# A change to a kernel

A Trainium2 kernel in raw Bass. Each change is traced through the code before it is run; then its result is given, and at the end why.

## The inputs

From the reference program:

~~~python
kernel_name = 'mk_seq_preln_d1_jaxref_r8_f1b352'
~~~

The reference program's inputs, by name, type and shape:

~~~text
L0_attn_x: float32 [8, 512, 128]
L0_attn_g: float32 [1]
L0_attn_uv_w: float32 [640, 128]
L0_attn_gamma: float32 [2, 128]
L0_attn_beta: float32 [2, 128]
L0_attn_w_rel: float32 [255]
L0_attn_o_w: float32 [128, 256]
L0_attn_res_scale: float32 [128]
L0_ffn_gamma: float32 [128]
L0_ffn_beta: float32 [128]
L0_ffn_Wr: float32 [128, 8]
L0_ffn_br: float32 [8]
L0_ffn_W1: float32 [8, 128, 512]
L0_ffn_b1: float32 [8, 512]
L0_ffn_W2: float32 [8, 512, 128]
L0_ffn_b2: float32 [8, 128]
~~~

## The kernel

This version passes the check below. Parts that the changes do not touch are left out, as marked.

~~~python
import concourse.bass as bass
from concourse import mybir
from contextlib import ExitStack
BATCH, L, D, S, E = 8, 512, 128, 128, 256
NE, F, TOPK = 8, 512, 2
P = 128
T = L // P
NT = BATCH * T
ROWS = BATCH * L
REGION = ROWS + P
SLOTS = NE * REGION + P
NSLOT = 16
FIRST, OLD = 5, 6
NA = FIRST * L * TOPK // P - (NE - 1)
NB1 = (OLD * L * TOPK - NA * P + NE * (P - 1)) // P
NBLK = ROWS * TOPK // P + NE - 1
NB = NBLK - NA
RW = D + 2
NOWHERE = ROWS * TOPK + 808
EPS = 1e-5
POOL0, ROPE, SOFT, TOP, POS = 22, 3, 7, 3, 6
TABA, TAIL_AT, TABB = 16, 2, 21
HALF = S // 2
PARTS = ((0, 0), (0, 1), (1, 0))
XN_AT, ROUTER_AT, EXP_AT, PREFIX_AT, COUNT_AT = 3, 5, 7, 8, 10
SCATTER_AT, TAILS_AT, ADD_AT = 11, 29, 61
WROW = F + D + T
def build_layer(nc, x, g, uv_w, gamma, beta, w_rel, o_w, res_scale, ffn_gamma, ffn_beta,
                Wr, br, W1, b1, W2, b2, rope_cos, rope_sin, out):
    f32, f32r, u32, i32 = mybir.dt.float32, mybir.dt.float32r, mybir.dt.uint32, mybir.dt.int32
    ALU = mybir.AluOpType
    ACT = mybir.ActivationFunctionType
    AX = mybir.AxisListType.X
    slots = nc.dram_tensor("slots", [SLOTS, RW], f32).ap()
    y2 = nc.dram_tensor("y2", [ROWS * TOPK, D], f32).ap()
    w_long = nc.dram_tensor("w_long", [1, 2 * L - 1], f32).ap()
    NREL = w_rel.shape[1]
    ctx = ExitStack()
    with ctx:
        def sb(name, shape, dt=f32):
            return ctx.enter_context(nc.sbuf_tensor(name, shape, dt))
        def sem(name):
            return ctx.enter_context(nc.semaphore(name))
        def ps(name, shape):
            return ctx.enter_context(nc.psum_tensor(name, shape, f32))
        B_xT, B_m = ps("B_xT", [P, 512]), ps("B_m", [P, 512])
        B_uv, B_S, B_o = ps("B_uv", [P, 1024]), ps("B_S", [P, 2, 512]), ps("B_o", [P, 1024])
        B_T = (B_xT[:, 0:P], B_S[:, 0, 0:P])
# ... lines 49 to 52 left out
        ones = sb("ones", [P, P])
        before = sb("before", [P, P])
# ... lines 55 to 64 left out
        ow_raw = sb("ow_raw", [P, E])
        uvT = sb("uvT", [P, 2, 5 * P], f32r)
        owT = sb("owT", [P, 2, D])
        G = sb("G", [P, 2, 7 * P], f32r)
        ident_r = sb("ident_r", [P, P], f32r)
        gb = sb("gb", [P, 2, 2])
        g_half = sb("g_half", [P, 2])
        g_col = sb("g_col", [P, 1])
        cosT = sb("cosT", [P, L])
        sinT = sb("sinT", [P, L])
# ... lines 75 to 86 left out
        acc = sb("acc", [P, NT, D])
# ... lines 88 to 100 left out
        res = sb("res", [P, T, D])
        xT = sb("xT", [P, 2, 2, L], f32r)
        th_u = sb("th_u", [P, 1024])
        th_b = sb("th_b", [P, L])
        th_v = sb("th_v", [P, 1024])
        u2 = sb("u2", [P, 2, 1024])
        v2 = sb("v2", [P, 2, T, E])
        base2 = sb("base2", [P, L])
        gbase = sb("gbase", [P, 2, L])
        gswap = sb("gswap", [P, 2, L])
        t1 = sb("t1", [P, 2, L])
        w_row = th_u[0:1, 0:2 * L - 1]
        t2 = sb("t2", [P, 2, L])
        qk = sb("qk", [P, 2, L])
        s_rel = sb("s_rel", [P, 2, L])
        w_skew = s_rel[:, :, :].rearrange("p k l -> p (k l)")[:, 0:7 * P]
        K = sb("K", [P, T, L])
        go = sb("go", [P, 2, L])
        x1 = sb("x1", [P, T, D])
        st2 = sb("st2", [P, T, 6])
        mv2 = sb("mv2", [P, T, 2])
        pw2 = sb("pw2", [P, 2, T])
        rs2 = sb("rs2", [P, 2, T])
        sc2 = sb("sc2", [P, T])
        mr2 = sb("mr2", [P, T])
        rows = sb("rows", [P, 2, TOPK, T, RW])
        xnT = sb("xnT", [P, L])
        lg = sb("lg", [P, T, NE + 8])
        lm = sb("lm", [P, T, NE + TOPK])
        ex = sb("ex", [P, T, NE + TOPK])
        sm = sb("sm", [P, T])
        ri = sb("ri", [P, T])
        i8 = sb("i8", [P, T, 8], u32)
# ... lines 134 to 172 left out
        yb = u2[:, :, :].rearrange("p q l -> p (q l)").rearrange("p (n d) -> p n d", n=NSLOT)
        fin = [x_all[:, b * T * TOPK:(b + 1) * T * TOPK, :].rearrange("p (t k) d -> p t k d", k=TOPK) for b in range(4)]
        fin += [w.rearrange("p k l -> p (k l)").rearrange("p (t k d) -> p t k d", t=T, k=TOPK)
                for w in (gbase[:, :, :], gswap[:, :, :])]
        fin += [v2[:, q, :, :].rearrange("p t (k d) -> p t k d", k=TOPK) for q in range(2)]
        s_dve0, s_act0 = sem("setup_dve_step"), sem("table_loaded")
        s_ld_uvw, s_ld_b1, s_ld_small, s_ld_skew = sem("uvw_loaded"), sem("b1_loaded"), sem("small_loaded"), sem("skew_loaded")
        s_w_row, s_ld_rope, s_ld_rep, s_ld_w1 = sem("bias_row_filled"), sem("rope_loaded"), sem("rep_loaded"), sem("w1_loaded")
        s_ld_w2, s_ld_b2 = sem("w2_loaded"), sem("b2_loaded")
        s_ld_affine = sem("ffn_affine_loaded")
        s_pool0 = sem("pool_constants")
        s_wT_ps, s_wT = sem("weights_transposed_psum"), sem("weights_transposed")
        s_gh = sem("g_half_ready")
        s_b1_ps, s_b1 = sem("b1T_ps"), sem("b1T_step")
        s_c_ps, s_c_rows, s_d_ps, s_d = sem("c_rows_ps"), sem("c_rows_ready"), sem("d_ps"), sem("d_ready")
        x_loaded = sem("x_loaded")
        ln1_step, ln1_var, ln1_rstd = sem("ln1_step"), sem("ln1_var"), sem("ln1_rstd")
        mr1_ready, rg_ready, xs_ready, z_ready, res_step = sem("mr1_ready"), sem("rg_ready"), sem("xs_ready"), sem("z_ready"), sem("res_step")
        xT_ps, xT_ready, xT_split = sem("xT_ps"), sem("xT_ready"), sem("xT_split")
        proj_ps, tanh_done, silu_done = sem("proj_ps"), sem("tanh_done"), sem("silu_done")
        scaled, rope_step = sem("base_scaled"), sem("rope_step")
        s_ps, k_step = sem("scores_ps"), sem("k_step")
        av_ps, gated, ow_ps, x1_ready = sem("av_ps"), sem("gated"), sem("ow_ps"), sem("x1_ready")
        ln2_step, ln2_var, ln2_rstd = sem("ln2_step"), sem("ln2_var"), sem("ln2_rstd")
        sc2_ready, xs2_ready, acc_ready = sem("sc2_ready"), sem("xs2_ready"), sem("acc_ready")
        xn_copied = sem("xn_copied")
        xnT_ps, xnT_ready, logit_ps = sem("xnT_ps"), sem("xnT_ready"), sem("logit_ps")
        soft_step, exp_done = sem("softmax_step"), sem("exp_done")
        top_step, prefix_ps, pos_step = sem("top_step"), sem("prefix_ps"), sem("pos_step")
        scattered = (sem("scattered_even"), sem("scattered_odd"))
# ... lines 203 to 219 left out
        def after(eng, s, value):
            if not isinstance(value, int) or value > 0:
                eng.wait_ge(s, value)
        def tok(b):
            return bass.ds(b * T, T)
        def apart(eng):
            eng.sem_inc(takes_wait[eng.engine], 1)
        def pipeline(eng):
            def at(t):
                return [b if 0 <= b < BATCH else None for b in (t + 2, t + 1, t, t - 1)] + [t]
            for t in range(-2, BATCH):
                yield at(t)
        def loads_of(n):
            return 16 * (n // NSLOT + 1)
        def puts_below(k, end):
            return 16 * len(range(k, end, NSLOT))
# ... lines 236 to 244 left out
        def _(sp):
            def load_x(b):
                if b > 0:
                    sp.wait_ge(x_loaded, 16 * b)
                sp.dma_start(x_all[:, b * T:(b + 1) * T, :],
                             x[b, :, :].rearrange("(t p) d -> p t d", p=P)).then_inc(x_loaded, 16)
# ... lines 251 to 254 left out
            sp.wait_ge(s_w_row, 1)
            sp.dma_start(w_long, w_row[:, :]).then_inc(s_ld_skew, 16)
            sp.dma_start(cosT[:, :], rope_cos).then_inc(s_ld_rope, 16)
            sp.dma_start(sinT[:, :], rope_sin).then_inc(s_ld_rope, 16)
            sp.wait_ge(s_ld_skew, 32)
            sp.dma_start(w_skew[:, :], bass.AP(tensor=w_long.tensor, offset=0,
                                               ap=[[1, P], [1, 7 * P]])).then_inc(s_ld_skew, 16)
            for rep, vector in ((res_rep, res_scale), (br_rep, br)):
                sp.dma_start(rep[:, :], vector.partition_broadcast(P)).then_inc(s_ld_rep, 16)
            load_x(2)
# ... lines 265 to 267 left out
                load_x(b)
            sp.wait_ge(s_pool0, POOL0)
            sp.dma_start(slots[NE * REGION:SLOTS, :], zrow[:, :]).then_inc(dump_zeroed, 16)
            def load_block(n):
                k = n % NSLOT
                row = sp.value_load(row_tab[0:1, n:n + 1], min_val=0, max_val=SLOTS - P)
                sp.dma_start(xb[:, k, :], slots[bass.ds(row, P), :]).then_inc(blk_loaded[k], 16)
# ... lines 275 to 277 left out
            for n in range(NBLK):
                if n >= NSLOT:
                    sp.wait_ge(y_ready, n - NSLOT + 1)
                    sp.wait_ge(blk_stored[n % NSLOT], 16 * (n // NSLOT))
                if n == TAILS_AT:
                    sp.wait_ge(tabB_step, TAIL_AT)
                    zero_tails(sp, range(NE))
                if n == NA:
# ... lines 286 to 312 left out
        def _(pool):
# ... lines 314 to 364 left out
            def scatter_tile(b, q, c):
                if c == 0:
                    pool.wait_ge(pos_step, POS * (b + 1))
                    pool.wait_ge(soft_step, SOFT * (b + 1))
                    pool.wait_ge(xn_copied, b + 1)
                pool.indirect_dma_start(
                    out=slots, out_offset=bass.IndirectOffsetOnAxis(ap=pos[:, q % 2, c:c + 1], axis=0),
                    in_=rows[:, q % 2, c // T, c % T, :], in_offset=None).then_inc(scattered[b % 2], 16)
# ... lines 373 to 405 left out
        def _(act):
            act.dma_start(w_row[:, 0:NREL], w_rel).then_inc(s_ld_skew, 16)
            act.dma_start(ow_raw[:, :], o_w).then_inc(s_ld_uvw, 16)
            with nc.allow_non_contiguous_dma(reason="512 words, once"):
                for n, w in enumerate((gamma, beta)):
                    act.dma_start(gb[:, n, :], w.rearrange("k s -> s k")).then_inc(s_ld_small, 16)
                act.dma_start(g_col[:, :], g.partition_broadcast(P)).then_inc(s_ld_small, 16)
# ... lines 413 to 416 left out
            act.dma_start(W2s[:, :].rearrange("p (e c d) -> p e c d", e=NE, c=T),
                          W2.rearrange("e (c p) d -> p e c d", p=P)).then_inc(s_ld_w2, 16)
            act.wait_ge(s_pool0, POOL0)
            nc.scalar.activation(xnT[:, 0:1], ones[:, 0:1], ACT.Tanh).then_inc(s_act0, 1)
            def evac_xT(b, q):
                act.wait_ge(xT_ps, b + 1)
                after(act, proj_ps, 3 * b - 3)
                nc.scalar.activation(xT[:, q % 2, 0, :], B_xT[:, :], ACT.Copy).then_inc(xT_ready, 1)
            def tanh(b, n):
                th, ps = ((th_b, B_xT), (th_u, B_uv), (th_v, B_uv))[n]
                act.wait_ge(proj_ps, 3 * b + n + 1)
                after(act, silu_done, 3 * b + n - 2)
                nc.scalar.activation(th[:, :], ps[:, :], ACT.Tanh, scale=0.5).then_inc(tanh_done, 1)
            def evac_xnT(b):
                act.wait_ge(xnT_ps, b + 1)
                after(act, logit_ps, b)
                after(act, s_ld_affine, 0 if b else 32)
                nc.scalar.activation(xnT[:, :], B_m[:, :], ACT.Identity, bias=fb_col[:, :],
                                     scale=fg_col[:, :]).then_inc(xnT_ready, 1)
            def exps(b):
                act.wait_ge(soft_step, SOFT * b + 3)
                nc.scalar.activation(ex[:, :, :], lm[:, :, :], ACT.Exp).then_inc(exp_done, 1)
            def tile_affine(outs, ins, scale, bias):
                for t in range(T):
                    last = nc.scalar.activation(outs(t), ins(t), ACT.Identity, bias=bias[:, t:t + 1],
                                                scale=scale[:, t:t + 1])
                return last
# ... lines 444 to 449 left out
            def first_norm(b, q):
                act.wait_ge(mr1_ready, b + 1)
                after(act, res_step, 2 * b - 2)
                apart(act)
                tile_affine(lambda t: z[:, q % 2, t, :], lambda t: x_all[:, bass.ds(b * T + t, 1), :].rearrange("p a d -> p (a d)"),
                            rs1[:, 0, :], mr1).then_inc(z_ready, 1)
            def squares(b, j):
                act.wait_ge(s_ps, 4 * b + j + 1)
                after(act, k_step, 8 * b + 2 * j - 2)
                nc.scalar.activation(s_rel[:, j % 2, :], B_S[:, j % 2, :], ACT.Relu).then_inc(k_step, 1)
                if j == 0:
                    after(act, av_ps, b)
                act.wait_ge(k_step, 8 * b + 2 * j + 1)
                nc.scalar.activation(K[:, j, :], s_rel[:, j % 2, :], ACT.Square).then_inc(k_step, 1)
            def scale_base(b):
                act.wait_ge(s_gh, 1)
                act.wait_ge(silu_done, 3 * b + 1)
                after(act, rope_step, ROPE * b - 1)
                for k in range(2):
                    nc.scalar.activation(gbase[:, k, :], base2[:, :], ACT.Identity, bias=gb[:, 1, k:k + 1],
                                         scale=g_half[:, k:k + 1]).then_inc(scaled, 1)
            def swap_base(b, lo, hi):
                act.wait_ge(scaled, 4 * b + 2)
                nc.scalar.activation(gswap[lo:lo + HALF, :, :], gbase[hi:hi + HALF, :, :], ACT.Copy).then_inc(scaled, 1)
            def residual_of_ffn(b):
                act.wait_ge(sc2_ready, b + 1)
                tile_affine(lambda t: acc[:, bass.ds(b * T + t, 1), :].rearrange("p a d -> p (a d)"),
                            lambda t: x1[:, t, :], sc2, mr2).then_inc(acc_ready, 1)
            def evac_d(h):
                act.wait_ge(s_d_ps, h + 1)
                nc.scalar.activation(d_b1[:, 4 * h:4 * h + 4, 0:D], B_m[:, :].rearrange("p (e d) -> p e d", d=D),
                                     ACT.Copy).then_inc(s_d, 1)
            def copy_rows(b, q):
                act.wait_ge(xs2_ready, b + 1)
                nc.scalar.activation(rows[:, q % 2, 1, :, 0:D], rows[:, q % 2, 0, :, 0:D], ACT.Copy).then_inc(xn_copied, 1)
            def weights_of(n):
                if n == 0:
                    act.wait_ge(tabA_step, TABA)
# ... lines 488 to 494 left out
            def block_input(n):
                act.wait_ge(xbT_ps, n + 1)
                after(act, h_ps, n - 1)
                nc.scalar.activation(xbT[:, n % 2, :], B_T[n % 2], ACT.Identity, bias=fb_col[:, :],
                                     scale=fg_col[:, :]).then_inc(xbT_ready, 1)
# ... lines 500 to 502 left out
                                     scale=xb[:, n % NSLOT, D + 1:D + 2]).then_inc(y_ready, 1)
            for n, p, a, r, q in pipeline(act):
                if p is not None:
                    tanh(p, 0)
                if a is not None:
                    squares(a, 0)
                    squares(a, 1)
                if p is not None:
                    scale_base(p)
                if a is not None:
                    squares(a, 2)
                    squares(a, 3)
                if p is not None and a is None:
                    act.wait_ge(s_ld_skew, 32)
                if p is not None:
                    tanh(p, 1)
                    swap_base(p, 0, HALF)
                    swap_base(p, HALF, 0)
                if a == 0:
                    evac_d(0)
                    evac_d(1)
                if r is not None:
                    evac_xnT(r)
                if n is not None:
                    scaled_x(n)
                if r is not None:
                    residual_of_ffn(r)
                if a == BATCH - 1:
                    weights_of(0)
                if n is not None:
                    evac_xT(n, q)
                if r is not None:
                    exps(r)
                    copy_rows(r, q + 1)
                if p is not None:
                    tanh(p, 2)
                if n is not None:
                    first_norm(n, q)
            block_input(0)
            weights_of(1)
            block_input(1)
            for n in range(NBLK + 2):
# ... lines 545 to 549 left out
                    block_input(n + 2)
                if n == XN_AT:
                    evac_xnT(BATCH - 1)
                    residual_of_ffn(BATCH - 1)
                if n == EXP_AT:
                    exps(BATCH - 1)
                    copy_rows(BATCH - 1, BATCH - 1)
            for k in range(NSLOT):
                act.wait_ge(blk_stored[k], puts_below(k, NBLK))
            for h in range(2):
# ... lines 560 to 566 left out
        def _(te):
# ... lines 568 to 577 left out
            te.wait_ge(s_wT, 2)
            def bias_window():
                te.wait_ge(s_ld_skew, 48)
                for s in range(7):
                    d = 6 - s
                    last = nc.tensor.matmul(B_o[:, s * P:(s + 1) * P], w_skew[:, d * P:(d + 1) * P], flip[:, :],
                                            start=True, stop=True)
                last.then_inc(s_wT_ps, 1)
# ... lines 586 to 631 left out
            def scores(b):
                te.wait_ge(rope_step, ROPE * (b + 1))
                for j in range(T):
                    if not isinstance(b, int) or 4 * b + j >= 2:
                        te.wait_ge(k_step, 8 * b + 2 * j - 3)
                    nc.tensor.matmul(B_S[:, j % 2, :], qk[:, 1, j * P:(j + 1) * P], qk[:, 0, :],
                                     start=True, stop=False)
                    for part in range(2):
                        last = nc.tensor.matmul(B_S[:, j % 2, :], ident_r[:, :], G[:, part, (3 - j) * P:(3 - j) * P + L],
                                                start=False, stop=(part == 1))
                    last.then_inc(s_ps, 1)
            def attend(b, q, tiles):
                if 0 in tiles:
# ... lines 645 to 783 left out
        def _(dve):
            def chain(s, total, b):
                count = [0]
                def link(ins, wait=True):
                    count[0] += 1
                    assert count[0] <= total
                    ins.then_inc(s, 1)
                    if wait:
                        dve.wait_ge(s, total * b + count[0])
                return link
# ... lines 794 to 797 left out
            cp(before_r[:, :], before[:, :])
            ts(selcum[:, :], ones[:, 0:NE], 0.0, None, ALU.mult).then_inc(s_dve0, 1)
            dve.wait_ge(s_ld_skew, 16)
            cp(w_row[:, NREL:], w_row[:, NREL - 1:NREL].broadcast_to([1, 2 * L - 1 - NREL])).then_inc(s_w_row, 1)
            def small_weights():
                dve.wait_ge(s_ld_small, 16 * 4)
                ts(g_half[:, :], gb[:, 0, :], 0.5, None, ALU.mult).then_inc(s_gh, 1)
            def weights():
                dve.wait_ge(s_wT_ps, 1)
                cp(uvT[:, 0, :], B_uv[:, 0:640]).then_inc(s_wT, 1)
# ... lines 808 to 821 left out
            def bias_window():
                dve.wait_ge(s_wT_ps, 2)
                cp(ident_r[:, :], ident[:, :])
                cp(G[:, 0, :], B_o[:, 0:7 * P]).then_inc(s_wT, 1)
                dve.wait_ge(s_wT, 3)
                tt(G[:, 1, :], B_o[:, 0:7 * P], G[:, 0, :].bitcast(f32), ALU.subtract).then_inc(s_wT, 1)
            def ln1_stats(b):
                link = chain(ln1_step, 3, b)
                dve.wait_ge(x_loaded, 16 * b + 16)
# ... lines 831 to 848 left out
            def xT_rest(b, q):
                dve.wait_ge(xT_ready, b + 1)
                tt(xT[:, q % 2, 1, :], B_xT[:, :], xT[:, q % 2, 0, :].bitcast(f32), ALU.subtract).then_inc(xT_split, 1)
            def silu(b, n, q):
                dve.wait_ge(tanh_done, 3 * b + n + 1)
                if n == 0:
                    after(dve, scaled, 4 * b)
                if n == 1:
                    after(dve, gated, b - 1)
                if n == 2:
                    after(dve, av_ps, b - 1)
                o, th, ps = ((base2[:, :], th_b, B_xT), (u2[:, q % 2, :], th_u, B_uv),
                             (v2[:, q % 2, :, :].rearrange("p t e -> p (t e)"), th_v, B_uv))[n]
                stt(o, th[:, :], 1.0, ps[:, :], ALU.add, ALU.mult).then_inc(silu_done, 1)
            both = [P, 2, L]
            def rope_cos(b):
                dve.wait_ge(s_ld_rope, 32)
                dve.wait_ge(scaled, 4 * b + 2)
                after(dve, rope_step, ROPE * b)
                tt(t1[:, :, :], gbase[:, :, :], cosT[:, :].unsqueeze(1).broadcast_to(both),
                   ALU.mult).then_inc(rope_step, 1)
            def rope_sin(b):
                after(dve, rope_step, ROPE * b)
                dve.wait_ge(scaled, 4 * b + 4)
                tt(t2[:, :, :], gswap[:, :, :], sinT[:, :].unsqueeze(1).broadcast_to(both),
                   ALU.mult).then_inc(rope_step, 1)
            def rope_sum(b):
                dve.wait_ge(rope_step, ROPE * b + 2)
                after(dve, s_ps, 4 * b)
                tt(qk[:, :, :], t1[:, :, :], t2[:, :, :], ALU.add).then_inc(rope_step, 1)
            def gate(b, q):
                dve.wait_ge(av_ps, b + 1)
                after(dve, ow_ps, b)
                tt(go[:, :, :], B_o[:, :].rearrange("p (c l) -> p c l", c=2),
                   u2[:, q % 2, :].rearrange("p (c l) -> p c l", c=2), ALU.mult).then_inc(gated, 1)
            def ln2_stats(b):
                link = chain(ln2_step, 2, b)
                dve.wait_ge(ow_ps, b + 1)
                dve.wait_ge(res_step, 2 * b + 2)
                after(dve, acc_ready, b)
                stt(x1[:, :, :], B_o[:, 0:T * D].rearrange("p (t d) -> p t d", t=T), 1.0 / (4 * S), res[:, :, :],
                    ALU.mult, ALU.add).then_inc(x1_ready, 1)
                dve.wait_ge(x1_ready, b + 1)
                for t in range(T):
                    last = nc.vector.bn_stats(st2[:, t, :], x1[:, t, :])
                link(last)
                apart(dve)
                for t in range(T):
# ... lines 897 to 899 left out
                ts(pw2[:, 1, :], mv2[:, :, 1], 1.0 + EPS, EPS * EPS, ALU.mult, ALU.add).then_inc(ln2_var, 1)
            def ln2_apply(b, q):
                dve.wait_ge(ln2_rstd, b + 1)
                ts(sc2[:, :], rs2[:, 0, :], 1.0, None, ALU.add)
                stt(mr2[:, :], mv2[:, :, 0], -1.0, rs2[:, 0, :], ALU.mult, ALU.mult).then_inc(sc2_ready, 1)
                after(dve, scattered[b % 2], 16 * TOPK * T * (b // 2))
                for t in range(T):
                    last = ts(rows[:, q % 2, 0, t, 0:D], x1[:, t, :], mv2[:, t, 0:1], rs2[:, 1, t:t + 1],
                              ALU.subtract, ALU.mult)
                last.then_inc(xs2_ready, 1)
            def logits(b):
# ... lines 911 to 922 left out
                return link
            def softmax(b, q, link):
                dve.wait_ge(exp_done, b + 1)
                link(red(sm[:, :], ex[:, :, 0:NE], AX, ALU.add))
                link(nc.vector.reciprocal(ri[:, :], sm[:, :]))
                link(tt(rows[:, q % 2, :, :, D + 1:D + 2].rearrange("p k t a -> p t (k a)"), ex[:, :, NE:NE + TOPK],
                        ri[:, :].unsqueeze(2).broadcast_to([P, T, TOPK]), ALU.mult), wait=False)
# ... lines 930 to 981 left out
                def link(ins):
                    count[0] += 1
                    ins.then_inc(seg_known, 1)
                    dve.wait_ge(seg_known, count[0])
# ... lines 986 to 1050 left out
            def add_choice(i):
                b, k = i // TOPK, i % TOPK
                a = acc[:, b * T:(b + 1) * T, :]
                if i == 0:
                    dve.wait_ge(acc_ready, BATCH)
                if k == 0:
                    dve.wait_ge(fin_loaded[b], 16)
                else:
# ... lines 1059 to 1061 left out
            dve.wait_ge(s_pool0, POOL0)
            first_table, rest = table_a(), segments()
            for n, p, a, r, q in pipeline(dve):
                if p is not None:
                    silu(p, 0, q + 1)
                if n is not None:
                    ln1_stats(n)
                if n is not None and p is None:
                    small_weights()
                if r is not None:
                    ln2_apply(r, q + 1)
                if a == BATCH - 2:
# ... lines 1074 to 1079 left out
                    next(rest)
                if p is not None:
                    rope_cos(p)
                if p is not None and a is None:
                    silu(p, 1, q + 1)
                if n is not None:
                    ln1_apply(n)
                if n is not None and p is None:
                    weights()
                if p is not None and a is not None:
                    silu(p, 1, q + 1)
                if p is not None:
                    rope_sin(p)
                if p is not None and a is None:
# ... lines 1094 to 1108 left out
                    top(r)
                if a == BATCH - 1:
                    hidden_relu(0)
                if r is not None:
                    softmax(r, q + 1, link)
                if n is not None or a == BATCH - 2:
                    if a is not None:
                        gate(a, q)
                if p is not None:
                    silu(p, 2, q + 1)
                if a is not None:
                    ln2_stats(a)
                if r is not None:
                    positions(r, q + 1)
            table = table_b()
            for n in range(NBLK + 2):
# ... lines 1125 to 1152 left out
_INS = ["L0_attn_x", "L0_attn_g", "L0_attn_uv_w", "L0_attn_gamma", "L0_attn_beta", "L0_attn_w_rel",
# ... lines 1154 to 1161 left out
def kernel(**inputs):
# ... lines 1163 to 1169 left out
    args = [nc.dram_tensor(name, a.shape, mybir.dt.from_np(a.dtype), kind="ExternalInput").ap()
            for name, a in arrays.items()]
    out = nc.dram_tensor("out", (BATCH, L, D), mybir.dt.float32, kind="ExternalOutput").ap()
# ... lines 1173 to 1176 left out
~~~

## The check

Each version is built for the chip and then run in the instruction-level simulator with its race detector on. The run must end, and the outputs must be finite and agree with the reference within bounds. A version can fail by a data race, a semaphore race, a deadlock, NaN or inf, wrong values, a read of memory that it has not written, or a refusal by the build. The simulator fills memory that was never written with NaN and refuses most reads of bytes that still belong to an earlier tile. The race detector takes semaphore waits and drains, with what follows from them, as order. Queue order serves between TensorE's matmuls and transposes, except in the row-tile case below; on another engine it does not order a compute instruction's write after an earlier compute instruction's read, whatever the distance. It also counts as data races, when nothing orders them, two engines on one PSUM bank and 32-partition quadrant, reads included; two matmuls from different row tiles of one tiling mode into one bank and quadrant; and two Pool instructions in which different Q7 cores both read or both write the same 16 partitions, the cores being counted from each operand's start partition. A wait on an engine's compute instruction covers its earlier compute instructions. Most reads of SBUF or PSUM bytes last written under another tensor's name are refused, padding included.

## Change 1, to the kernel above

~~~diff
--- before.py
+++ after.py
@@ -18,12 +18,12 @@
 RW = D + 2
 NOWHERE = ROWS * TOPK + 808
 EPS = 1e-5
-POOL0, ROPE, SOFT, TOP, POS = 22, 3, 7, 3, 6
+POOL0, ROPE, SOFT, TOP, POS = 22, 4, 10, 3, 6
 TABA, TAIL_AT, TABB = 16, 2, 21
 HALF = S // 2
 PARTS = ((0, 0), (0, 1), (1, 0))
 XN_AT, ROUTER_AT, EXP_AT, PREFIX_AT, COUNT_AT = 3, 5, 7, 8, 10
-SCATTER_AT, TAILS_AT, ADD_AT = 11, 29, 61
+SCATTER_AT, TAILS_AT, ADD_AT, RES_AT = 11, 29, 61, 4
 WROW = F + D + T
 def build_layer(nc, x, g, uv_w, gamma, beta, w_rel, o_w, res_scale, ffn_gamma, ffn_beta,
                 Wr, br, W1, b1, W2, b2, rope_cos, rope_sin, out):
@@ -33,7 +33,7 @@
     AX = mybir.AxisListType.X
     slots = nc.dram_tensor("slots", [SLOTS, RW], f32).ap()
     y2 = nc.dram_tensor("y2", [ROWS * TOPK, D], f32).ap()
-    w_long = nc.dram_tensor("w_long", [1, 2 * L - 1], f32).ap()
+    w_long = nc.dram_tensor("w_long", [1, 3 * P], f32).ap()
     NREL = w_rel.shape[1]
     ctx = ExitStack()
     with ctx:
@@ -65,10 +65,10 @@
         ow_raw = sb("ow_raw", [P, E])
         uvT = sb("uvT", [P, 2, 5 * P], f32r)
         owT = sb("owT", [P, 2, D])
-        G = sb("G", [P, 2, 7 * P], f32r)
+        G = sb("G", [P, 2, 2 * P], f32r)
+        w_last = sb("w_last", [P, 1])
         ident_r = sb("ident_r", [P, P], f32r)
         gb = sb("gb", [P, 2, 2])
-        g_half = sb("g_half", [P, 2])
         g_col = sb("g_col", [P, 1])
         cosT = sb("cosT", [P, L])
         sinT = sb("sinT", [P, L])
@@ -101,32 +101,31 @@
         res = sb("res", [P, T, D])
         xT = sb("xT", [P, 2, 2, L], f32r)
         th_u = sb("th_u", [P, 1024])
-        th_b = sb("th_b", [P, L])
         th_v = sb("th_v", [P, 1024])
         u2 = sb("u2", [P, 2, 1024])
         v2 = sb("v2", [P, 2, T, E])
         base2 = sb("base2", [P, L])
         gbase = sb("gbase", [P, 2, L])
-        gswap = sb("gswap", [P, 2, L])
         t1 = sb("t1", [P, 2, L])
-        w_row = th_u[0:1, 0:2 * L - 1]
+        w_row = th_u[0:1, 0:3 * P]
         t2 = sb("t2", [P, 2, L])
         qk = sb("qk", [P, 2, L])
         s_rel = sb("s_rel", [P, 2, L])
-        w_skew = s_rel[:, :, :].rearrange("p k l -> p (k l)")[:, 0:7 * P]
+        w_skew = s_rel[:, :, :].rearrange("p k l -> p (k l)")[:, 0:2 * P]
         K = sb("K", [P, T, L])
         go = sb("go", [P, 2, L])
-        x1 = sb("x1", [P, T, D])
         st2 = sb("st2", [P, T, 6])
         mv2 = sb("mv2", [P, T, 2])
         pw2 = sb("pw2", [P, 2, T])
         rs2 = sb("rs2", [P, 2, T])
-        sc2 = sb("sc2", [P, T])
-        mr2 = sb("mr2", [P, T])
+        sc2 = sb("sc2", [P, NT])
+        mr2 = sb("mr2", [P, NT])
         rows = sb("rows", [P, 2, TOPK, T, RW])
         xnT = sb("xnT", [P, L])
         lg = sb("lg", [P, T, NE + 8])
         lm = sb("lm", [P, T, NE + TOPK])
+        th = sb("th", [P, T, NE + TOPK])
+        em = sb("em", [P, T, NE + TOPK])
         ex = sb("ex", [P, T, NE + TOPK])
         sm = sb("sm", [P, T])
         ri = sb("ri", [P, T])
@@ -173,29 +172,28 @@
         yb = u2[:, :, :].rearrange("p q l -> p (q l)").rearrange("p (n d) -> p n d", n=NSLOT)
         fin = [x_all[:, b * T * TOPK:(b + 1) * T * TOPK, :].rearrange("p (t k) d -> p t k d", k=TOPK) for b in range(4)]
         fin += [w.rearrange("p k l -> p (k l)").rearrange("p (t k d) -> p t k d", t=T, k=TOPK)
-                for w in (gbase[:, :, :], gswap[:, :, :])]
+                for w in (gbase[:, :, :], th_v[:, :].rearrange("p (k l) -> p k l", k=2))]
         fin += [v2[:, q, :, :].rearrange("p t (k d) -> p t k d", k=TOPK) for q in range(2)]
         s_dve0, s_act0 = sem("setup_dve_step"), sem("table_loaded")
         s_ld_uvw, s_ld_b1, s_ld_small, s_ld_skew = sem("uvw_loaded"), sem("b1_loaded"), sem("small_loaded"), sem("skew_loaded")
         s_w_row, s_ld_rope, s_ld_rep, s_ld_w1 = sem("bias_row_filled"), sem("rope_loaded"), sem("rep_loaded"), sem("w1_loaded")
         s_ld_w2, s_ld_b2 = sem("w2_loaded"), sem("b2_loaded")
-        s_ld_affine = sem("ffn_affine_loaded")
+        s_ld_affine, s_ld_last = sem("ffn_affine_loaded"), sem("last_bias_loaded")
         s_pool0 = sem("pool_constants")
         s_wT_ps, s_wT = sem("weights_transposed_psum"), sem("weights_transposed")
-        s_gh = sem("g_half_ready")
         s_b1_ps, s_b1 = sem("b1T_ps"), sem("b1T_step")
         s_c_ps, s_c_rows, s_d_ps, s_d = sem("c_rows_ps"), sem("c_rows_ready"), sem("d_ps"), sem("d_ready")
         x_loaded = sem("x_loaded")
         ln1_step, ln1_var, ln1_rstd = sem("ln1_step"), sem("ln1_var"), sem("ln1_rstd")
         mr1_ready, rg_ready, xs_ready, z_ready, res_step = sem("mr1_ready"), sem("rg_ready"), sem("xs_ready"), sem("z_ready"), sem("res_step")
         xT_ps, xT_ready, xT_split = sem("xT_ps"), sem("xT_ready"), sem("xT_split")
-        proj_ps, tanh_done, silu_done = sem("proj_ps"), sem("tanh_done"), sem("silu_done")
+        proj_ps, silu_done = sem("proj_ps"), sem("silu_done")
         scaled, rope_step = sem("base_scaled"), sem("rope_step")
         s_ps, k_step = sem("scores_ps"), sem("k_step")
         av_ps, gated, ow_ps, x1_ready = sem("av_ps"), sem("gated"), sem("ow_ps"), sem("x1_ready")
         ln2_step, ln2_var, ln2_rstd = sem("ln2_step"), sem("ln2_var"), sem("ln2_rstd")
         sc2_ready, xs2_ready, acc_ready = sem("sc2_ready"), sem("xs2_ready"), sem("acc_ready")
-        xn_copied = sem("xn_copied")
+        xn_copied = (sem("xn_copied_even"), sem("xn_copied_odd"))
         xnT_ps, xnT_ready, logit_ps = sem("xnT_ps"), sem("xnT_ready"), sem("logit_ps")
         soft_step, exp_done = sem("softmax_step"), sem("exp_done")
         top_step, prefix_ps, pos_step = sem("top_step"), sem("prefix_ps"), sem("pos_step")
@@ -255,10 +253,11 @@
             sp.wait_ge(s_w_row, 1)
             sp.dma_start(w_long, w_row[:, :]).then_inc(s_ld_skew, 16)
             sp.dma_start(cosT[:, :], rope_cos).then_inc(s_ld_rope, 16)
-            sp.dma_start(sinT[:, :], rope_sin).then_inc(s_ld_rope, 16)
+            for lo, hi in ((0, HALF), (HALF, 0)):
+                sp.dma_start(sinT[lo:lo + HALF, :], rope_sin[hi:hi + HALF, :]).then_inc(s_ld_rope, 16)
             sp.wait_ge(s_ld_skew, 32)
             sp.dma_start(w_skew[:, :], bass.AP(tensor=w_long.tensor, offset=0,
-                                               ap=[[1, P], [1, 7 * P]])).then_inc(s_ld_skew, 16)
+                                               ap=[[1, P], [1, 2 * P]])).then_inc(s_ld_skew, 16)
             for rep, vector in ((res_rep, res_scale), (br_rep, br)):
                 sp.dma_start(rep[:, :], vector.partition_broadcast(P)).then_inc(s_ld_rep, 16)
             load_x(2)
@@ -268,6 +267,12 @@
                 load_x(b)
             sp.wait_ge(s_pool0, POOL0)
             sp.dma_start(slots[NE * REGION:SLOTS, :], zrow[:, :]).then_inc(dump_zeroed, 16)
+            def copy_rows(b):
+                sp.wait_ge(xs2_ready, b + 1)
+                after(sp, scattered[b % 2], 16 * TOPK * T * (b // 2))
+                sp.dma_start(rows[:, b % 2, 1, :, 0:D], rows[:, b % 2, 0, :, 0:D]).then_inc(xn_copied[b % 2], 16)
+            for b in range(BATCH - 1):
+                copy_rows(b)
             def load_block(n):
                 k = n % NSLOT
                 row = sp.value_load(row_tab[0:1, n:n + 1], min_val=0, max_val=SLOTS - P)
@@ -279,6 +284,8 @@
                 if n >= NSLOT:
                     sp.wait_ge(y_ready, n - NSLOT + 1)
                     sp.wait_ge(blk_stored[n % NSLOT], 16 * (n // NSLOT))
+                if n == NSLOT + 2:
+                    copy_rows(BATCH - 1)
                 if n == TAILS_AT:
                     sp.wait_ge(tabB_step, TAIL_AT)
                     zero_tails(sp, range(NE))
@@ -366,7 +373,7 @@
                 if c == 0:
                     pool.wait_ge(pos_step, POS * (b + 1))
                     pool.wait_ge(soft_step, SOFT * (b + 1))
-                    pool.wait_ge(xn_copied, b + 1)
+                    pool.wait_ge(xn_copied[b % 2], 16 * (b // 2 + 1))
                 pool.indirect_dma_start(
                     out=slots, out_offset=bass.IndirectOffsetOnAxis(ap=pos[:, q % 2, c:c + 1], axis=0),
                     in_=rows[:, q % 2, c // T, c % T, :], in_offset=None).then_inc(scattered[b % 2], 16)
@@ -406,6 +413,8 @@
         def _(act):
             act.dma_start(w_row[:, 0:NREL], w_rel).then_inc(s_ld_skew, 16)
             act.dma_start(ow_raw[:, :], o_w).then_inc(s_ld_uvw, 16)
+            with nc.allow_non_contiguous_dma(reason="one word for all partitions, once"):
+                act.dma_start(w_last[:, :], w_rel[0, NREL - 1:NREL].partition_broadcast(P)).then_inc(s_ld_last, 16)
             with nc.allow_non_contiguous_dma(reason="512 words, once"):
                 for n, w in enumerate((gamma, beta)):
                     act.dma_start(gb[:, n, :], w.rearrange("k s -> s k")).then_inc(s_ld_small, 16)
@@ -417,16 +426,22 @@
             act.dma_start(W2s[:, :].rearrange("p (e c d) -> p e c d", e=NE, c=T),
                           W2.rearrange("e (c p) d -> p e c d", p=P)).then_inc(s_ld_w2, 16)
             act.wait_ge(s_pool0, POOL0)
-            nc.scalar.activation(xnT[:, 0:1], ones[:, 0:1], ACT.Tanh).then_inc(s_act0, 1)
+            nc.scalar.activation(xnT[:, 0:1], ones[:, 0:1], ACT.Silu).then_inc(s_act0, 1)
             def evac_xT(b, q):
                 act.wait_ge(xT_ps, b + 1)
                 after(act, proj_ps, 3 * b - 3)
                 nc.scalar.activation(xT[:, q % 2, 0, :], B_xT[:, :], ACT.Copy).then_inc(xT_ready, 1)
-            def tanh(b, n):
-                th, ps = ((th_b, B_xT), (th_u, B_uv), (th_v, B_uv))[n]
+            def silu(b, n, q):
                 act.wait_ge(proj_ps, 3 * b + n + 1)
-                after(act, silu_done, 3 * b + n - 2)
-                nc.scalar.activation(th[:, :], ps[:, :], ACT.Tanh, scale=0.5).then_inc(tanh_done, 1)
+                if n == 0:
+                    after(act, scaled, 2 * b)
+                if n == 1:
+                    after(act, gated, b - 1)
+                if n == 2:
+                    after(act, av_ps, b - 1)
+                o, ps = ((base2[:, :], B_xT), (u2[:, q % 2, :], B_uv),
+                         (v2[:, q % 2, :, :].rearrange("p t e -> p (t e)"), B_uv))[n]
+                nc.scalar.activation(o, ps[:, :], ACT.Silu).then_inc(silu_done, 1)
             def evac_xnT(b):
                 act.wait_ge(xnT_ps, b + 1)
                 after(act, logit_ps, b)
@@ -435,7 +450,7 @@
                                      scale=fg_col[:, :]).then_inc(xnT_ready, 1)
             def exps(b):
                 act.wait_ge(soft_step, SOFT * b + 3)
-                nc.scalar.activation(ex[:, :, :], lm[:, :, :], ACT.Exp).then_inc(exp_done, 1)
+                nc.scalar.activation(th[:, :, :], lm[:, :, :], ACT.Tanh, scale=0.5).then_inc(exp_done, 1)
             def tile_affine(outs, ins, scale, bias):
                 for t in range(T):
                     last = nc.scalar.activation(outs(t), ins(t), ACT.Identity, bias=bias[:, t:t + 1],
@@ -456,32 +471,28 @@
             def squares(b, j):
                 act.wait_ge(s_ps, 4 * b + j + 1)
                 after(act, k_step, 8 * b + 2 * j - 2)
-                nc.scalar.activation(s_rel[:, j % 2, :], B_S[:, j % 2, :], ACT.Relu).then_inc(k_step, 1)
+                after(act, s_ld_last, 0 if b else 16)
+                nc.scalar.activation(s_rel[:, j % 2, :], B_S[:, j % 2, :], ACT.Relu, bias=w_last[:, :]).then_inc(k_step, 1)
                 if j == 0:
                     after(act, av_ps, b)
                 act.wait_ge(k_step, 8 * b + 2 * j + 1)
                 nc.scalar.activation(K[:, j, :], s_rel[:, j % 2, :], ACT.Square).then_inc(k_step, 1)
             def scale_base(b):
-                act.wait_ge(s_gh, 1)
+                after(act, s_ld_small, 0 if b else 16 * 4)
                 act.wait_ge(silu_done, 3 * b + 1)
                 after(act, rope_step, ROPE * b - 1)
                 for k in range(2):
                     nc.scalar.activation(gbase[:, k, :], base2[:, :], ACT.Identity, bias=gb[:, 1, k:k + 1],
-                                         scale=g_half[:, k:k + 1]).then_inc(scaled, 1)
-            def swap_base(b, lo, hi):
-                act.wait_ge(scaled, 4 * b + 2)
-                nc.scalar.activation(gswap[lo:lo + HALF, :, :], gbase[hi:hi + HALF, :, :], ACT.Copy).then_inc(scaled, 1)
-            def residual_of_ffn(b):
-                act.wait_ge(sc2_ready, b + 1)
-                tile_affine(lambda t: acc[:, bass.ds(b * T + t, 1), :].rearrange("p a d -> p (a d)"),
-                            lambda t: x1[:, t, :], sc2, mr2).then_inc(acc_ready, 1)
+                                         scale=gb[:, 0, k:k + 1]).then_inc(scaled, 1)
+            def residual_of_ffn(i):
+                act.wait_ge(sc2_ready, i // T + 1)
+                act.wait_ge(xs2_ready, i // T + 1)
+                nc.scalar.activation(acc[:, i, :], acc[:, i, :], ACT.Identity, bias=mr2[:, i:i + 1],
+                                     scale=sc2[:, i:i + 1]).then_inc(acc_ready, 1)
             def evac_d(h):
                 act.wait_ge(s_d_ps, h + 1)
                 nc.scalar.activation(d_b1[:, 4 * h:4 * h + 4, 0:D], B_m[:, :].rearrange("p (e d) -> p e d", d=D),
                                      ACT.Copy).then_inc(s_d, 1)
-            def copy_rows(b, q):
-                act.wait_ge(xs2_ready, b + 1)
-                nc.scalar.activation(rows[:, q % 2, 1, :, 0:D], rows[:, q % 2, 0, :, 0:D], ACT.Copy).then_inc(xn_copied, 1)
             def weights_of(n):
                 if n == 0:
                     act.wait_ge(tabA_step, TABA)
@@ -503,41 +514,35 @@
                                      scale=xb[:, n % NSLOT, D + 1:D + 2]).then_inc(y_ready, 1)
             for n, p, a, r, q in pipeline(act):
                 if p is not None:
-                    tanh(p, 0)
-                if a is not None:
-                    squares(a, 0)
-                    squares(a, 1)
-                if p is not None:
                     scale_base(p)
                 if a is not None:
-                    squares(a, 2)
-                    squares(a, 3)
+                    for j in range(T):
+                        squares(a, j)
                 if p is not None and a is None:
                     act.wait_ge(s_ld_skew, 32)
                 if p is not None:
-                    tanh(p, 1)
-                    swap_base(p, 0, HALF)
-                    swap_base(p, HALF, 0)
+                    silu(p, 1, q + 1)
                 if a == 0:
                     evac_d(0)
                     evac_d(1)
-                if r is not None:
-                    evac_xnT(r)
                 if n is not None:
                     scaled_x(n)
                 if r is not None:
-                    residual_of_ffn(r)
+                    evac_xnT(r)
+                if n is not None and a is not None:
+                    first_norm(n, q)
                 if a == BATCH - 1:
                     weights_of(0)
                 if n is not None:
                     evac_xT(n, q)
                 if r is not None:
                     exps(r)
-                    copy_rows(r, q + 1)
+                if n is not None and a is None:
+                    first_norm(n, q)
                 if p is not None:
-                    tanh(p, 2)
+                    silu(p, 2, q + 1)
                 if n is not None:
-                    first_norm(n, q)
+                    silu(n, 0, q)
             block_input(0)
             weights_of(1)
             block_input(1)
@@ -550,10 +555,10 @@
                     block_input(n + 2)
                 if n == XN_AT:
                     evac_xnT(BATCH - 1)
-                    residual_of_ffn(BATCH - 1)
+                if RES_AT <= n < RES_AT + NT:
+                    residual_of_ffn(n - RES_AT)
                 if n == EXP_AT:
                     exps(BATCH - 1)
-                    copy_rows(BATCH - 1, BATCH - 1)
             for k in range(NSLOT):
                 act.wait_ge(blk_stored[k], puts_below(k, NBLK))
             for h in range(2):
@@ -578,8 +583,8 @@
             te.wait_ge(s_wT, 2)
             def bias_window():
                 te.wait_ge(s_ld_skew, 48)
-                for s in range(7):
-                    d = 6 - s
+                for s in range(2):
+                    d = 1 - s
                     last = nc.tensor.matmul(B_o[:, s * P:(s + 1) * P], w_skew[:, d * P:(d + 1) * P], flip[:, :],
                                             start=True, stop=True)
                 last.then_inc(s_wT_ps, 1)
@@ -634,11 +639,13 @@
                 for j in range(T):
                     if not isinstance(b, int) or 4 * b + j >= 2:
                         te.wait_ge(k_step, 8 * b + 2 * j - 3)
-                    nc.tensor.matmul(B_S[:, j % 2, :], qk[:, 1, j * P:(j + 1) * P], qk[:, 0, :],
-                                     start=True, stop=False)
-                    for part in range(2):
-                        last = nc.tensor.matmul(B_S[:, j % 2, :], ident_r[:, :], G[:, part, (3 - j) * P:(3 - j) * P + L],
-                                                start=False, stop=(part == 1))
+                    varies = (2 - j) * P
+                    last = nc.tensor.matmul(B_S[:, j % 2, :], qk[:, 1, j * P:(j + 1) * P], qk[:, 0, :],
+                                            start=True, stop=True)
+                    if varies > 0:
+                        for part in range(2):
+                            last = nc.tensor.matmul(B_S[:, j % 2, L - varies:], ident_r[:, :], G[:, part, 0:varies],
+                                                    start=False, stop=(part == 1), skip_group_check=True)
                     last.then_inc(s_ps, 1)
             def attend(b, q, tiles):
                 if 0 in tiles:
@@ -798,10 +805,7 @@
             cp(before_r[:, :], before[:, :])
             ts(selcum[:, :], ones[:, 0:NE], 0.0, None, ALU.mult).then_inc(s_dve0, 1)
             dve.wait_ge(s_ld_skew, 16)
-            cp(w_row[:, NREL:], w_row[:, NREL - 1:NREL].broadcast_to([1, 2 * L - 1 - NREL])).then_inc(s_w_row, 1)
-            def small_weights():
-                dve.wait_ge(s_ld_small, 16 * 4)
-                ts(g_half[:, :], gb[:, 0, :], 0.5, None, ALU.mult).then_inc(s_gh, 1)
+            cp(w_row[:, NREL:], w_row[:, NREL - 1:NREL].broadcast_to([1, 3 * P - NREL])).then_inc(s_w_row, 1)
             def weights():
                 dve.wait_ge(s_wT_ps, 1)
                 cp(uvT[:, 0, :], B_uv[:, 0:640]).then_inc(s_wT, 1)
@@ -822,9 +826,11 @@
             def bias_window():
                 dve.wait_ge(s_wT_ps, 2)
                 cp(ident_r[:, :], ident[:, :])
-                cp(G[:, 0, :], B_o[:, 0:7 * P]).then_inc(s_wT, 1)
+                dve.wait_ge(s_ld_last, 16)
+                ts(G[:, 0, :], B_o[:, 0:2 * P], w_last[:, :], None, ALU.subtract).then_inc(s_wT, 1)
                 dve.wait_ge(s_wT, 3)
-                tt(G[:, 1, :], B_o[:, 0:7 * P], G[:, 0, :].bitcast(f32), ALU.subtract).then_inc(s_wT, 1)
+                stt(G[:, 1, :], B_o[:, 0:2 * P], w_last[:, :], G[:, 0, :].bitcast(f32), ALU.subtract,
+                    ALU.subtract).then_inc(s_wT, 1)
             def ln1_stats(b):
                 link = chain(ln1_step, 3, b)
                 dve.wait_ge(x_loaded, 16 * b + 16)
@@ -849,31 +855,21 @@
             def xT_rest(b, q):
                 dve.wait_ge(xT_ready, b + 1)
                 tt(xT[:, q % 2, 1, :], B_xT[:, :], xT[:, q % 2, 0, :].bitcast(f32), ALU.subtract).then_inc(xT_split, 1)
-            def silu(b, n, q):
-                dve.wait_ge(tanh_done, 3 * b + n + 1)
-                if n == 0:
-                    after(dve, scaled, 4 * b)
-                if n == 1:
-                    after(dve, gated, b - 1)
-                if n == 2:
-                    after(dve, av_ps, b - 1)
-                o, th, ps = ((base2[:, :], th_b, B_xT), (u2[:, q % 2, :], th_u, B_uv),
-                             (v2[:, q % 2, :, :].rearrange("p t e -> p (t e)"), th_v, B_uv))[n]
-                stt(o, th[:, :], 1.0, ps[:, :], ALU.add, ALU.mult).then_inc(silu_done, 1)
             both = [P, 2, L]
             def rope_cos(b):
-                dve.wait_ge(s_ld_rope, 32)
-                dve.wait_ge(scaled, 4 * b + 2)
+                dve.wait_ge(s_ld_rope, 48)
+                dve.wait_ge(scaled, 2 * b + 2)
                 after(dve, rope_step, ROPE * b)
                 tt(t1[:, :, :], gbase[:, :, :], cosT[:, :].unsqueeze(1).broadcast_to(both),
                    ALU.mult).then_inc(rope_step, 1)
             def rope_sin(b):
                 after(dve, rope_step, ROPE * b)
-                dve.wait_ge(scaled, 4 * b + 4)
-                tt(t2[:, :, :], gswap[:, :, :], sinT[:, :].unsqueeze(1).broadcast_to(both),
-                   ALU.mult).then_inc(rope_step, 1)
+                dve.wait_ge(scaled, 2 * b + 2)
+                for lo, hi in ((0, HALF), (HALF, 0)):
+                    tt(t2[lo:lo + HALF, :, :], gbase[hi:hi + HALF, :, :],
+                       sinT[hi:hi + HALF, :].unsqueeze(1).broadcast_to([HALF, 2, L]), ALU.mult).then_inc(rope_step, 1)
             def rope_sum(b):
-                dve.wait_ge(rope_step, ROPE * b + 2)
+                dve.wait_ge(rope_step, ROPE * b + 3)
                 after(dve, s_ps, 4 * b)
                 tt(qk[:, :, :], t1[:, :, :], t2[:, :, :], ALU.add).then_inc(rope_step, 1)
             def gate(b, q):
@@ -885,12 +881,12 @@
                 link = chain(ln2_step, 2, b)
                 dve.wait_ge(ow_ps, b + 1)
                 dve.wait_ge(res_step, 2 * b + 2)
-                after(dve, acc_ready, b)
-                stt(x1[:, :, :], B_o[:, 0:T * D].rearrange("p (t d) -> p t d", t=T), 1.0 / (4 * S), res[:, :, :],
+                x1 = acc[:, tok(b), :]
+                stt(x1, B_o[:, 0:T * D].rearrange("p (t d) -> p t d", t=T), 1.0 / S, res[:, :, :],
                     ALU.mult, ALU.add).then_inc(x1_ready, 1)
                 dve.wait_ge(x1_ready, b + 1)
                 for t in range(T):
-                    last = nc.vector.bn_stats(st2[:, t, :], x1[:, t, :])
+                    last = nc.vector.bn_stats(st2[:, t, :], acc[:, b * T + t, :])
                 link(last)
                 apart(dve)
                 for t in range(T):
@@ -900,11 +896,11 @@
                 ts(pw2[:, 1, :], mv2[:, :, 1], 1.0 + EPS, EPS * EPS, ALU.mult, ALU.add).then_inc(ln2_var, 1)
             def ln2_apply(b, q):
                 dve.wait_ge(ln2_rstd, b + 1)
-                ts(sc2[:, :], rs2[:, 0, :], 1.0, None, ALU.add)
-                stt(mr2[:, :], mv2[:, :, 0], -1.0, rs2[:, 0, :], ALU.mult, ALU.mult).then_inc(sc2_ready, 1)
+                ts(sc2[:, tok(b)], rs2[:, 0, :], 1.0, None, ALU.add)
+                stt(mr2[:, tok(b)], mv2[:, :, 0], -1.0, rs2[:, 0, :], ALU.mult, ALU.mult).then_inc(sc2_ready, 1)
                 after(dve, scattered[b % 2], 16 * TOPK * T * (b // 2))
                 for t in range(T):
-                    last = ts(rows[:, q % 2, 0, t, 0:D], x1[:, t, :], mv2[:, t, 0:1], rs2[:, 1, t:t + 1],
+                    last = ts(rows[:, q % 2, 0, t, 0:D], acc[:, b * T + t, :], mv2[:, t, 0:1], rs2[:, 1, t:t + 1],
                               ALU.subtract, ALU.mult)
                 last.then_inc(xs2_ready, 1)
             def logits(b):
@@ -923,6 +919,9 @@
                 return link
             def softmax(b, q, link):
                 dve.wait_ge(exp_done, b + 1)
+                link(ts(em[:, :, :], th[:, :, :], -1.0, 1.0, ALU.mult, ALU.add))
+                link(nc.vector.reciprocal(em[:, :, :], em[:, :, :]))
+                link(stt(ex[:, :, :], th[:, :, :], 1.0, em[:, :, :], ALU.add, ALU.mult))
                 link(red(sm[:, :], ex[:, :, 0:NE], AX, ALU.add))
                 link(nc.vector.reciprocal(ri[:, :], sm[:, :]))
                 link(tt(rows[:, q % 2, :, :, D + 1:D + 2].rearrange("p k t a -> p t (k a)"), ex[:, :, NE:NE + TOPK],
@@ -1052,7 +1051,7 @@
                 b, k = i // TOPK, i % TOPK
                 a = acc[:, b * T:(b + 1) * T, :]
                 if i == 0:
-                    dve.wait_ge(acc_ready, BATCH)
+                    dve.wait_ge(acc_ready, NT)
                 if k == 0:
                     dve.wait_ge(fin_loaded[b], 16)
                 else:
@@ -1062,12 +1061,10 @@
             dve.wait_ge(s_pool0, POOL0)
             first_table, rest = table_a(), segments()
             for n, p, a, r, q in pipeline(dve):
-                if p is not None:
-                    silu(p, 0, q + 1)
                 if n is not None:
                     ln1_stats(n)
                 if n is not None and p is None:
-                    small_weights()
+                    dve.wait_ge(s_ld_small, 16 * 4)
                 if r is not None:
                     ln2_apply(r, q + 1)
                 if a == BATCH - 2:
@@ -1080,14 +1077,10 @@
                     next(rest)
                 if p is not None:
                     rope_cos(p)
-                if p is not None and a is None:
-                    silu(p, 1, q + 1)
                 if n is not None:
                     ln1_apply(n)
                 if n is not None and p is None:
                     weights()
-                if p is not None and a is not None:
-                    silu(p, 1, q + 1)
                 if p is not None:
                     rope_sin(p)
                 if p is not None and a is None:
@@ -1109,16 +1102,15 @@
                     top(r)
                 if a == BATCH - 1:
                     hidden_relu(0)
+                if a is not None and a < BATCH - 1:
+                    gate(a, q)
                 if r is not None:
                     softmax(r, q + 1, link)
-                if n is not None or a == BATCH - 2:
-                    if a is not None:
-                        gate(a, q)
-                if p is not None:
-                    silu(p, 2, q + 1)
+                if r is not None and a < BATCH - 1:
+                    positions(r, q + 1)
                 if a is not None:
                     ln2_stats(a)
-                if r is not None:
+                if r is not None and a == BATCH - 1:
                     positions(r, q + 1)
             table = table_b()
             for n in range(NBLK + 2):
~~~

### Trace

1. Hunks in order.
   - Constants: ROPE 3→4, SOFT 7→10, new RES_AT=4.
   - `w_long`/`w_row` shrink to 384 words, `w_skew` to 256 columns, `G` to [P,2,256]; `w_last` is new.
   - `g_half`, `th_b`, `gswap`, `x1` go; `sc2`/`mr2` become [P,32]; `th`, `em` are new; `fin[5]` moves to `th_v`.
   - Semaphores: `s_ld_last` new, `s_gh` and `tanh_done` gone, `xn_copied` split by parity.
   - SP: sin halves loaded swapped; `copy_rows` becomes a DMA. Pool: wait on the split semaphore.
   - ACT: Silu directly, tanh for exp, Relu with bias, in-place `residual_of_ffn`, new order.
   - TE: two bias blocks, bias added to a column suffix of B_S.
   - DVE: silu removed, G minus `w_last`, two-part `rope_sin`, x1 in `acc`, softmax from tanh, gate and positions earlier.

2. Does the shorter window give the same bias? Old column (3-j)P+l of G holds `w_long[511+jP+i-l]`. New column u holds `w_long[255-u+i]`; with l = 512-(2-j)128+u that is again 511+128j+i-l. The highest skew read is 127+255=382, inside 384. j=0 adds 256 columns, j=1 adds 128, j=2 and 3 none. Columns not added have index at least 256, where the old row held its filler if NREL ≤ 257. NREL is `w_rel.shape[1]`, 255 by the input list. `w_last` returns through `bias=w_last[:, :]` before the Relu, so the sum agrees under that bound.

3. Does the suffix accumulate? The first matmul has start=True over all 512 columns and sets their bits; the suffix matmuls have start=False, so they add, as the Trainium skill's PSUM page states. Stop has no effect there. B_S bank j%2 is reused after `k_step` 8b+2j-3, which is Relu j-2: closed.

4. Is `w_last` written in time? Its DMA gives 16 on `s_ld_last`. DVE waits 16 before G, and ACT waits 16 in batch 0. The DVE ops have one PSUM tensor and a [P,1] scalar: legal. G part 1 waits `s_wT` 3 after part 0.

5. Scaling: the old silu was (1+tanh(x/2))x, twice silu. The 0.5 in `g_half` and 1/(4S) undid it; now `gb[:, 0, k]` and 1/S do. Values agree.

6. Rope. sinT[0:64] holds sin[64:128] and the reverse. t2[0:64] takes gbase[64:128] times sinT[64:128], that is sin[0:64]: right. Both inputs start on the same partition. The loads give 16+32=48, as waited. Steps are cos 1, sin 2, sum 1, total 4; the sum waits 4b+3; `scale_base` at b=1 waits 3, after both sin reads of gbase. `scaled` is 2 per batch, and base2's rewrite waits 2b: closed.

7. Silu counts. ACT issues silu(0,0); then (0,1),(0,2),(1,0); so values 1,2,3,4, matching 3b+n+1. u2 waits gated b-1, v2 waits av_ps b-1, both two-deep. Can silu(n,0) at the end of an iteration deadlock if TE projects the base only in the next one? In the passing order ACT had tanh(p,0) ahead of squares(a,0), and DVE had silu(p,0) ahead of ln1_stats and ln2_apply. Scores at j=2 need squares(a,0). So TE's base projection cannot sit behind those, and TE reaches it without the next ACT or DVE iteration: closed.

8. Softmax. With t=tanh(x/2), exp x = (1+t)/(1-t): em=1-t, reciprocal, (t+1)*em. Three added links give SOFT=10. `link` waits between them. If lm is the logit minus its maximum, t is at most 0 and em at least 1; those lines of logits are left out. th's next write waits 10(b+1)+3, after its readers.

9. acc as x1. ln2_stats writes acc rows once per batch. bn_stats follows the `x1_ready` wait, which also covers the earlier mv2 and st2 reads on DVE. ACT overwrites in place after `sc2_ready` and `xs2_ready` i//4+1, covering all DVE readers. n=4..35 gives i=0..31, inside 73 trips, so acc_ready reaches 32 before additions at 61. sc2 and mr2 have a column per tile, so no reuse hazard.

10. copy_rows as DMA. b%2 equals (q+1)%2 for r. The source is ready by `xs2_ready`; the target is free after scattered 128*(b//2): b=0 waits 0, b=2 waits 128, b=6 waits 384. Pool waits 16*(b//2+1), b=7: 64. The next ln2_apply of that parity waits for the scatters, themselves after the copy, so the source is safe. The last copy sits at SP n=18, needing y_ready 3 and the store of block 2, while the first 18 loads are issued already. Pool's last scatter, from 11, needs it, but block 2's result needs nothing from block 18: no cycle in the printed lines. NA=33 is later.

11. Does removing DVE's silu lose an order? Its wait on tanh(p,0) also placed ACT's first_norm(p), the reader of rs1 and mr1, before ln1_stats(n). In steady state first_norm now precedes evac_xT, so xT_rest's wait on `xT_ready` covers it. For the first two iterations first_norm comes after evac_xT, and rope_cos's wait on `scaled` comes only after ln1_stats. mr1 is thus covered before ln1_apply from batch 1; rs1 is written through ln1_pow, whose waits are left out. Open, not shown as a race.

12. first_norm(n) waits `res_step` 2n-2, that is residual(a), before evac_xT. If DVE ran xT_rest(n) before residual(a), this would be a cycle; the placement is left out, so it is not decided.

13. gate(a) needs attend only, and ACT's squares do not need softmax. positions(r) before ln2_stats needs prefix, fed by top, issued earlier. The bodies in TE are left out; the printed waits show no cycle. `fin[5]` in `th_v` has no other printed writer left.

14. Weighing: counts, indices and algebra close. The riskiest new access is the in-place acc activation, closed by `act.wait_ge(xs2_ready, i // T + 1)`. The rs1 reuse in the first iterations and the residual placement remain on unseen lines. The forecast is a pass, with a data race as the likeliest alternative.

Verdict before the run: it passes the check (chance of passing: 69 in 100).

### Result

The version passed the check.

## Why change 1 passed

A near version failed with a semaphore race:

~~~text
SemaphoreRace: SP (I-84) increments semaphore 151:xn_copied from 16 to 32 and is not ordered after Pool (I-1459)'s wait for it >= 16, which can be met by SP (I-82) (incremented it to 16) and also by this update: on hardware the wait may pass after either.
~~~

From that version to this one:

~~~diff
--- before.py
+++ after.py
@@ -194,5 +194,5 @@
         ln2_step, ln2_var, ln2_rstd = sem("ln2_step"), sem("ln2_var"), sem("ln2_rstd")
         sc2_ready, xs2_ready, acc_ready = sem("sc2_ready"), sem("xs2_ready"), sem("acc_ready")
-        xn_copied = sem("xn_copied")
+        xn_copied = (sem("xn_copied_even"), sem("xn_copied_odd"))
         xnT_ps, xnT_ready, logit_ps = sem("xnT_ps"), sem("xnT_ready"), sem("logit_ps")
         soft_step, exp_done = sem("softmax_step"), sem("exp_done")
@@ -271,5 +271,5 @@
                 sp.wait_ge(xs2_ready, b + 1)
                 after(sp, scattered[b % 2], 16 * TOPK * T * (b // 2))
-                sp.dma_start(rows[:, b % 2, 1, :, 0:D], rows[:, b % 2, 0, :, 0:D]).then_inc(xn_copied, 16)
+                sp.dma_start(rows[:, b % 2, 1, :, 0:D], rows[:, b % 2, 0, :, 0:D]).then_inc(xn_copied[b % 2], 16)
             for b in range(BATCH - 1):
                 copy_rows(b)
@@ -374,5 +374,5 @@
                     pool.wait_ge(pos_step, POS * (b + 1))
                     pool.wait_ge(soft_step, SOFT * (b + 1))
-                    pool.wait_ge(xn_copied, 16 * (b + 1))
+                    pool.wait_ge(xn_copied[b % 2], 16 * (b // 2 + 1))
                 pool.indirect_dma_start(
                     out=slots, out_offset=bass.IndirectOffsetOnAxis(ap=pos[:, q % 2, c:c + 1], axis=0),
~~~

The riskiest place is the semaphore of the DMA that copies the second choice's rows. SP issues the copies of successive batches, waiting for `xs2_ready` but not for Pool's wait on the copy before.

With one `xn_copied`, the near version let SP's I-84 take it from 16 to 32 while Pool's I-1459 wait for 16 was unordered with that step; likely batches 0 and 1. `scattered[b % 2]` could not order neighbouring batches: for b=1 its value is 0, so `after` emits no wait.

Here `.then_inc(xn_copied[b % 2], 16)` gives neighbours different semaphores. The next copy on the same one is batch b+2. It waits at `after(sp, scattered[b % 2], 16 * TOPK * T * (b // 2))`: for b=2, 128, meaning all eight scatters of batch 0. Pool issues those only after its `xn_copied[b % 2]` wait, so the increment is ordered after it. Pool's targets are 16, 32, 48 and 64 per parity.

The deciding rule, for DMA increments like these, is that an increment which a wait did not count must be ordered after the wait or after the increments that the wait counted; the message reports a case of neither. The Trainium skill's DMA page supports it: two DMAs in flight on one semaphore can meet a wait before the first has landed. The chip is not run.

The trace in hindsight. Step 10 came nearest: it set out the scatter waits 0, 128, 384 and the target 64, but used them for data reuse and never asked whether the next copy's increment could meet Pool's wait. Step 14 ranked the in-place `acc` write riskiest instead.

Step 13 is false: "gate(a) needs attend only". `gate` waits for `av_ps` b+1 and also `ow_ps` b.

Steps 7, 8, 11, 12 and 13 leaned on left-out lines: the TE order, the logits, `ln1_pow`, the residual's place, prefix. The pass settles, for the simulator and this input, the open doubts of steps 11 and 12.

To carry over. When a copy moves to a DMA issued ahead for several batches, check that each later increment of its completion semaphore is ordered after the consumer's earlier wait or after the increments that this wait counted; splitting by parity works only where a wait ties batch b+2 to batch b's consumer or to the completion of batch b's copy.
